# A change to a kernel

A Trainium2 kernel in Tile. Each change is traced through the code before it is run; then its result is given, and at the end why.

## The inputs

The reference program's inputs, by name, type and shape:

~~~text
L0_attn_x: float32 [4, 1024, 256]
L0_attn_norm_scale: float32 [256]
L0_attn_w_in: float32 [256, 1024]
L0_attn_conv_w: float32 [4, 1, 512]
L0_attn_conv_b: float32 [512]
L0_attn_A_log: float32 [512, 16]
L0_attn_D: float32 [512]
L0_attn_w_xproj: float32 [512, 48]
L0_attn_w_dt: float32 [16, 512]
L0_attn_b_dt: float32 [512]
L0_attn_w_out: float32 [512, 256]
L0_ffn_norm_weight: float32 [256]
L0_ffn_router_w: float32 [8, 256]
L0_ffn_sw1: float32 [256, 1024]
L0_ffn_sb1: float32 [1024]
L0_ffn_sw2: float32 [1024, 256]
L0_ffn_sb2: float32 [256]
L0_ffn_ew1: float32 [8, 256, 1024]
L0_ffn_eb1: float32 [8, 1024]
L0_ffn_ew2: float32 [8, 1024, 256]
L0_ffn_eb2: float32 [8, 256]
~~~

## The kernel

This version passes the check below.

~~~python
from contextlib import ExitStack
import concourse.bass as bass
import concourse.tile as tile
from concourse import mybir
from concourse.masks import make_identity
from concourse._compat import with_exitstack
F32 = mybir.dt.float32
AF = mybir.ActivationFunctionType
ALU = mybir.AluOpType
AX = mybir.AxisListType
P = 128
NSEQ, SEQ, D = 4, 1024, 256
DI = 2 * D
N = 16
R = 16
K = 4
H = 1024
E = 8
TOPK = 2
TC = 512
NCH = SEQ // TC
TT = TC // P
KD = D // P
KB = DI // P
HB = H // P
QUAD = 32
NPROJ = 4 * QUAD
CW, CB, CD, CDT, CA = 0, K, K + 1, K + 2, K + 3
NCHAN = K + 3 + N
SHARED = E
BS = P
GROUP = NSEQ * NCH
NGROUP = NSEQ * NCH // GROUP
CAP = GROUP * TC
FULL = TC * TOPK // BS
BLOCKS = [FULL * k + FULL - (E - 1) for k in range(GROUP - 1)] + [FULL * GROUP + E - 1]
BLOCKS = [after - (BLOCKS[k - 1] if k else 0) for k, after in enumerate(BLOCKS)]
NB = max(BLOCKS)
WEIGHT, TOKEN, W = D, D + 1, D + 2
NS = NB * BS + E * CAP
I32, U32 = mybir.dt.int32, mybir.dt.uint32
BF16 = mybir.dt.bfloat16
@with_exitstack
def mamba_moe_kernel(
    ctx: ExitStack,
    tc: tile.TileContext,
    x: bass.AP,
    norms: bass.AP,
    w_in: bass.AP,
    chan: bass.AP,
    w_xproj: bass.AP,
    w_dt: bass.AP,
    w_out: bass.AP,
    router: bass.AP,
    b1: bass.AP,
    b2: bass.AP,
    sw1: bass.AP,
    sw2: bass.AP,
    ew1: bass.AP,
    ew2: bass.AP,
    out: bass.AP,
):
    nc = tc.nc
    const = ctx.enter_context(tc.tile_pool(name="const", bufs=1))
    small = ctx.enter_context(tc.tile_pool(name="small", bufs=2))
    one = ctx.enter_context(tc.tile_pool(name="one", bufs=1))
    two = ctx.enter_context(tc.tile_pool(name="two", bufs=2))
    wide = ctx.enter_context(tc.tile_pool(name="wide", bufs=3))
    hid = ctx.enter_context(tc.tile_pool(name="hid", bufs=4))
    dram = ctx.enter_context(tc.tile_pool(name="dram", bufs=2, space=bass.MemoryType.DRAM))
    ps_mix = ctx.enter_context(tc.tile_pool(name="ps_mix", bufs=3, space=bass.MemoryType.PSUM))
    ps_da = ctx.enter_context(tc.tile_pool(name="ps_da", bufs=2, space=bass.MemoryType.PSUM))
    ps_up = ctx.enter_context(tc.tile_pool(name="ps_up", bufs=2, space=bass.MemoryType.PSUM))
    ps_dn = ctx.enter_context(tc.tile_pool(name="ps_dn", bufs=1, space=bass.MemoryType.PSUM))
    def load_x(b, c):
        t = two.tile([P, TT, D], F32, tag="x", name=f"x_{b}_{c}", bufs=3)
        nc.sync.dma_start(t, x[b, c * TC : (c + 1) * TC, :].rearrange("(t p) d -> p t d", p=P))
        return t
    first_x = load_x(0, 0)
    norms_sb = const.tile([P, 2, KD], F32, tag="norms", name="norms_sb")
    nc.sync.dma_start(norms_sb, norms)
    w_in_sb = const.tile([P, KD, 2 * DI], F32, tag="w_in", name="w_in_sb")
    for half in (slice(0, DI), slice(DI, 2 * DI)):
        nc.sync.dma_start(w_in_sb[:, :, half], w_in[:, half].rearrange("(k p) m -> p k m", p=P))
    chan_sb = const.tile([P, KB, NCHAN], F32, tag="chan", name="chan_sb")
    nc.sync.dma_start(chan_sb, chan.rearrange("(k p) m -> p k m", p=P))
    w_xp_sb = const.tile([P, KB, NPROJ], F32, tag="w_xp", name="w_xp_sb")
    nc.gpsimd.memset(w_xp_sb[:, :, R:QUAD], 0.0)
    for start, of in ((0, slice(0, R)),) + tuple((q * QUAD, slice(R, R + 2 * N)) for q in (1, 2, 3)):
        part = w_xproj[:, of].rearrange("(k p) m -> p k m", p=P)
        nc.sync.dma_start(w_xp_sb[:, :, start : start + part.shape[2]], part)
    w_dt_sb = const.tile([R, DI], F32, tag="w_dt", name="w_dt_sb")
    nc.sync.dma_start(w_dt_sb, w_dt)
    w_out_sb = const.tile([P, KB, D], F32, tag="w_out", name="w_out_sb")
    nc.sync.dma_start(w_out_sb, w_out.rearrange("(k p) m -> p k m", p=P))
    router_sb = const.tile([P, KD, E], F32, tag="router", name="router_sb")
    nc.sync.dma_start(router_sb, router.rearrange("(k p) e -> p k e", p=P))
    b2_sb = const.tile([E + 1, D], F32, tag="b2", name="b2_sb")
    nc.sync.dma_start(b2_sb, b2)
    ident = const.tile([P, P], F32, tag="ident", name="ident")
    make_identity(nc, ident)
    pick = const.tile([P, QUAD], BF16, tag="pick", name="pick")
    picked = one.tile([P, QUAD], F32, tag="o", name="picked")
    nc.vector.tensor_tensor(
        picked, ident[:, QUAD : 2 * QUAD], ident[:, 2 * QUAD : 3 * QUAD], ALU.add
    )
    nc.vector.tensor_tensor(pick, picked, ident[:, 3 * QUAD :], ALU.add)
    before = const.tile([P, E, E], F32, tag="before", name="before")
    nc.gpsimd.memset(before, 1.0)
    nc.gpsimd.affine_select(
        out=before,
        in_=before,
        pattern=[[1, E], [-1, E]],
        compare_op=ALU.is_gt,
        fill=0.0,
        base=0,
        channel_multiplier=0,
    )
    upper = const.tile([P, P], F32, tag="upper", name="upper")
    ones = const.tile([P, P], F32, tag="ones", name="ones")
    nc.gpsimd.memset(ones, 1.0)
    nc.gpsimd.memset(upper, 1.0)
    nc.gpsimd.affine_select(
        out=upper, in_=upper, pattern=[[1, P]], compare_op=ALU.is_gt, fill=0.0, base=0,
        channel_multiplier=-1,
    )
    count = max(NB, CAP // BS + 1)
    steps_i = one.tile([P, count], I32, tag="o", name="steps_i")
    nc.gpsimd.iota(steps_i, pattern=[[1, count]], base=0, channel_multiplier=0)
    steps = const.tile([P, count], F32, tag="steps", name="steps")
    nc.vector.tensor_copy(steps, steps_i)
    starts = const.tile([P, E], F32, tag="starts", name="starts")
    nc.vector.tensor_scalar(starts, steps[:, 0:E], float(CAP), float(NB * BS), ALU.mult, ALU.add)
    full_at = const.tile([P, CAP // BS + 1], F32, tag="full_at", name="full_at")
    nc.vector.tensor_scalar(full_at, steps[:, 0 : CAP // BS + 1], float(BS), None, ALU.mult)
    a_sb = chan_sb[:, :, CA : CA + N]
    nc.scalar.activation(a_sb, a_sb, AF.Exp)
    nc.vector.tensor_scalar(a_sb, a_sb, -1.0, None, ALU.mult)
    state = const.tile([P, KB, N], F32, tag="state", name="state")
    eps = const.tile([P, 1], F32, tag="eps", name="eps")
    nc.vector.memset(eps, 1e-5)
    halo = const.tile([P, KB, K - 1], F32, tag="halo", name="halo")
    rows_of, sums_of = [], []
    for g in range(NGROUP):
        rows_of.append(dram.tile([NS, W], F32, tag=f"rows{g}", name=f"rows{g}", bufs=1))
        sums_of.append(dram.tile([P + GROUP * TC, D], F32, tag=f"sums{g}", name=f"sums{g}", bufs=1))
    empty = one.tile([P, W], F32, tag="o", name="empty")
    nc.gpsimd.memset(empty, 0.0)
    nc.gpsimd.iota(
        empty[:, TOKEN : TOKEN + 1].bitcast(I32), pattern=[[1, 1]], base=0, channel_multiplier=1
    )
    def fill(g):
        nc.sync.dma_start(sums_of[g][0:P, :], empty[:, 0:D])
        rows = rows_of[g].rearrange("(n p) d -> p n d", p=P)
        for n in range(0, NS // P, 14):
            some = min(14, NS // P - n)
            nc.sync.dma_start(
                rows[:, n : n + some, :], empty.unsqueeze(1).to_broadcast([P, some, W])
            )
            yield
    def rsqrt(v, name):
        shape = list(v.shape)
        half = small.tile(shape, I32, tag="half", name=f"half_{name}")
        nc.vector.tensor_scalar(half, v.bitcast(I32), 1, None, ALU.logical_shift_right)
        y = small.tile(shape, F32, tag="root", name=f"root_{name}")
        nc.vector.tensor_scalar(y.bitcast(I32), half, -1.0, float(0x5F3759DF), ALU.mult, ALU.add)
        t = small.tile(shape, F32, tag="nt", name=f"nt_{name}")
        for _ in range(3):
            nc.gpsimd.tensor_tensor(t, y, y, ALU.mult)
            nc.gpsimd.tensor_tensor(t, t, v, ALU.mult)
            nc.gpsimd.tensor_scalar(t, t, -0.5, 1.5, ALU.mult, ALU.add)
            nc.gpsimd.tensor_tensor(y, y, t, ALU.mult)
        return y
    def stats(src, mv, tiles, name):
        for t in range(tiles.start, tiles.stop):
            st = small.tile([P, 6], F32, tag="bnst", name=f"bnst_{name}_{t}")
            nc.vector.bn_stats(st, src[:, t, :])
            nc.vector.bn_aggr(mv[:, t, :], st)
    def to_channels(hn, which, dst, name):
        for k in range(KD):
            pt = ps_mix.tile([P, TC], F32, tag="mix", name=f"pt_{name}_{k}")
            for t in range(TT):
                nc.tensor.transpose(
                    pt[:, t * P : (t + 1) * P], hn[:, t, k * P : (k + 1) * P], ident
                )
            yield
            nc.scalar.activation(
                dst[:, k, :], pt, AF.Identity, scale=norms_sb[:, which, k : k + 1]
            )
    def scaled(src, scale, mean, dst, name):
        tiles = src.shape[1]
        shift = small.tile([P, tiles], F32, tag="shift", name=f"shift_{name}")
        nc.gpsimd.tensor_tensor(shift, mean, scale, ALU.mult)
        nc.gpsimd.tensor_scalar(shift, shift, -1.0, 0.0, ALU.mult, ALU.add)
        for t in range(tiles):
            nc.scalar.activation(
                dst[:, t, 0:D], src[:, t, :], AF.Identity,
                bias=shift[:, t : t + 1], scale=scale[:, t : t + 1],
            )
    xs_in, gates, scans, channels, routes = {(0, 0): first_x}, {}, {}, {}, {}
    chunks = [(b, c) for b in range(NSEQ) for c in range(NCH)]
    sofar_of, done_of = {}, {}
    def front(b, c):
        s = f"{b}_{c}"
        x_sb = xs_in[b, c]
        hn = two.tile([P, TT, D], F32, tag="rowset", name=f"hn1_{s}")
        ms = small.tile([P, TT], F32, tag="ms", name=f"ms_{s}")
        for t in range(TT):
            nc.scalar.activation(
                hn[:, t, :], x_sb[:, t, :], AF.Square, accum_out=ms[:, t : t + 1]
            )
        nc.scalar.activation(ms, ms, AF.Identity, bias=eps, scale=1.0 / D)
        rstd = rsqrt(ms, f"r1_{s}")
        yield
        yield
        for t in range(TT):
            nc.scalar.activation(
                hn[:, t, :], x_sb[:, t, :], AF.Identity, scale=rstd[:, t : t + 1]
            )
        yield
        hT = one.tile([P, KD, TC], F32, tag="hT", name=f"hT_{s}")
        yield from to_channels(hn, 0, hT, f"n1_{s}")
        yield
        def projected(m):
            pi = ps_mix.tile([P, TC], F32, tag="mix", name=f"pi_{s}_{m}")
            for k in range(KD):
                nc.tensor.matmul(
                    pi, lhsT=w_in_sb[:, k, m * P : (m + 1) * P], rhs=hT[:, k, :],
                    start=(k == 0), stop=(k == KD - 1),
                )
            return pi
        def gate():
            res = one.tile([P, KB, TC], F32, tag="res", name=f"res_{s}")
            for m in range(KB):
                pi = projected(KB + m)
                yield
                nc.scalar.copy(res[:, m, :], pi)
                yield
            gates[b, c] = res
            if (b, c) == chunks[-1]:
                nc.scalar.activation(res, res, AF.Silu)
        xs = two.tile([P, KB, TC], F32, tag="xs", name=f"xs_{s}")
        for k in range(KB):
            pi, xk = projected(k), xs[:, k, :]
            yield
            nc.scalar.activation(
                xk, pi, AF.Identity,
                bias=chan_sb[:, k, CB : CB + 1], scale=chan_sb[:, k, CW + K - 1 : CW + K],
            )
            for back in range(1, K):
                tap = chan_sb[:, k, CW + K - 1 - back : CW + K - back]
                nc.vector.scalar_tensor_tensor(
                    xk[:, back:], pi[:, 0 : TC - back], tap, xk[:, back:], ALU.mult, ALU.add
                )
            if c + 1 < NCH:
                nc.scalar.copy(halo[:, k, :], pi[:, TC - (K - 1) :])
            yield
        if c > 0:
            come = one.tile([P, KB, K - 1], F32, tag="come", name=f"come_{s}")
            part = one.tile([P, KB, K - 1], F32, tag="come1", name=f"come1_{s}")
            for back in range(K - 1, 0, -1):
                to = come if back == K - 1 else part
                nc.gpsimd.tensor_tensor(
                    to[:, :, 0:back], halo[:, :, K - 1 - back :],
                    chan_sb[:, :, CW + K - 1 - back : CW + K - back].to_broadcast([P, KB, back]),
                    ALU.mult,
                )
                if back < K - 1:
                    nc.gpsimd.tensor_tensor(
                        come[:, :, 0:back], come[:, :, 0:back], part[:, :, 0:back], ALU.add
                    )
            nc.gpsimd.tensor_tensor(xs[:, :, 0 : K - 1], xs[:, :, 0 : K - 1], come, ALU.add)
        place = chunks.index((b, c))
        if place:
            gate_before = gates[chunks[place - 1]]
            nc.scalar.activation(gate_before, gate_before, AF.Silu)
        nc.scalar.activation(xs, xs, AF.Silu)
        pp = ps_mix.tile([NPROJ, TC], F32, tag="mix", name=f"pp_{s}")
        for k in range(KB):
            nc.tensor.matmul(
                pp, lhsT=w_xp_sb[:, k, :], rhs=xs[:, k, :], start=(k == 0), stop=(k == KB - 1)
            )
        parts = two.tile([NPROJ, TC], BF16, tag="parts", name=f"parts_{s}")
        yield
        proj = one.tile([R, TC], F32, tag="proj", name=f"proj_{s}")
        nc.scalar.copy(proj, pp[0:R, :])
        nc.scalar.copy(parts, pp)
        left = ps_mix.tile([NPROJ, TC], F32, tag="mix", name=f"left_{s}")
        low = slice(2 * QUAD, NPROJ)
        nc.vector.tensor_tensor(left[low, :], pp[low, :], parts[low, :], ALU.subtract)
        yield
        nc.scalar.copy(parts[low, :], left[low, :])
        low = slice(3 * QUAD, NPROJ)
        nc.vector.tensor_tensor(parts[low, :], left[low, :], parts[low, :], ALU.subtract)
        delta = two.tile([P, KB, TC], F32, tag="delta", name=f"delta_{s}")
        y = two.tile([P, KB, TC], F32, tag="y", name=f"y_{s}")
        for k in range(KB):
            pz = ps_mix.tile([P, TC], F32, tag="mix", name=f"pz_{s}_{k}")
            nc.tensor.matmul(
                pz, lhsT=w_dt_sb[:, k * P : (k + 1) * P], rhs=proj, start=True, stop=True
            )
            yield
            bdt = chan_sb[:, k, CDT : CDT + 1]
            dk = delta[:, k, :]
            e = two.tile([P, TC], F32, tag="e", name=f"e_{s}_{k}")
            nc.scalar.activation(e, pz, AF.Abs, bias=bdt)
            nc.scalar.activation(dk, pz, AF.Relu, bias=bdt)
            nc.scalar.activation(e, e, AF.Exp, scale=-1.0)
            u = ps_mix.tile([P, TC], F32, tag="mix", name=f"u_{s}_{k}")
            nc.scalar.activation(u, e, AF.Identity, bias=1.0)
            nc.scalar.activation(y[:, k, :], e, AF.Identity, bias=1.0)
            yield
            nc.vector.scalar_tensor_tensor(e, u, 1.0, e, ALU.subtract, ALU.subtract)
            nc.gpsimd.tensor_tensor(dk, dk, e, ALU.subtract)
        nc.scalar.activation(y, y, AF.Ln)
        nc.gpsimd.tensor_tensor(delta, delta, y, ALU.add)
        yield
        for k in range(KB):
            nc.scalar.activation(
                y[:, k, :], xs[:, k, :], AF.Identity, scale=chan_sb[:, k, CD : CD + 1]
            )
        nc.gpsimd.tensor_tensor(xs, xs, delta, ALU.mult)
        scans[b, c] = (xs, delta, y, parts, gate)
        yield
    def over_partitions(step, row):
        b, c, n = step
        pb = ps_mix.tile([P, TC], F32, tag="mix", name=f"pb_{b}_{c}_{row}")
        nc.tensor.matmul(
            pb, lhsT=pick[:, row : row + 1].to_broadcast([P, P]), rhs=scans[b, c][3],
            start=True, stop=True,
        )
        return pb
    on_pool = KB - 1
    def inputs(step, pb):
        b, c, n = step
        xs = scans[b, c][0]
        copy = two.tile([P, TC], F32, tag="b", name=f"b_{b}_{c}_{n}")
        nc.scalar.copy(copy, pb)
        hs = wide.tile([P, KB, TC], F32, tag="s", name=f"hs_{b}_{c}_{n}")
        nc.vector.tensor_tensor(
            hs[:, 0:on_pool, :], xs[:, 0:on_pool, :],
            pb.unsqueeze(1).to_broadcast([P, on_pool, TC]), ALU.mult,
        )
        nc.gpsimd.tensor_tensor(hs[:, on_pool, :], xs[:, on_pool, :], copy, ALU.mult)
        return hs
    def scan(step, hs, of):
        b, c, n = step
        delta = scans[b, c][1]
        for k in of:
            da = ps_da.tile([P, TC], F32, tag="da", name=f"da_{b}_{c}_{n}_{k}")
            nc.scalar.activation(
                da, delta[:, k, :], AF.Exp, scale=chan_sb[:, k, CA + n : CA + n + 1]
            )
            nc.vector.tensor_tensor_scan(
                hs[:, k, :], da, hs[:, k, :], 0.0 if c == 0 else state[:, k, n : n + 1],
                ALU.mult, ALU.add,
            )
    def keep(step, hs):
        b, c, n = step
        if c + 1 < NCH:
            nc.scalar.copy(state[:, :, n : n + 1], hs[:, :, TC - 1 : TC])
    def outputs(step, hs, pb):
        b, c, n = step
        y = scans[b, c][2]
        nc.vector.tensor_tensor(hs, hs, pb.unsqueeze(1).to_broadcast([P, KB, TC]), ALU.mult)
        nc.gpsimd.tensor_tensor(y, y, hs, ALU.add)
    def tail(b, c):
        s = f"{b}_{c}"
        g, at = divmod(chunks.index((b, c)), GROUP)
        own_sums = sums_of[g][P + at * TC : P + (at + 1) * TC, :]
        x_sb, res, y = xs_in.pop((b, c)), gates.pop((b, c)), scans.pop((b, c))[2]
        if (b, c) == chunks[-1]:
            for k in range(KB):
                nc.vector.tensor_tensor(y[:, k, :], y[:, k, :], res[:, k, :], ALU.mult)
        else:
            nc.gpsimd.tensor_tensor(y, y, res, ALU.mult)
            for _ in range(3):
                yield
        summed = two.tile([P, TT, D], F32, tag="rowset", name=f"summed_{s}")
        mv = small.tile([P, TT, 2], F32, tag="mv", name=f"mv_{s}")
        for half in range(2):
            po = ps_mix.tile([P, TT // 2, D], F32, tag="mix", name=f"po_{s}_{half}")
            for i in range(TT // 2):
                t = half * TT // 2 + i
                for k in range(KB):
                    nc.tensor.matmul(
                        po[:, i, :], lhsT=y[:, k, t * P : (t + 1) * P], rhs=w_out_sb[:, k, :],
                        start=(k == 0), stop=(k == KB - 1),
                    )
            yield
            two_of = slice(half * TT // 2, (half + 1) * TT // 2)
            nc.vector.scalar_tensor_tensor(
                summed[:, two_of, :], x_sb[:, two_of, :], 2.0, po, ALU.mult, ALU.add
            )
            stats(summed, mv, two_of, s)
            yield
        var = small.tile([P, 2, TT], F32, tag="var", name=f"var_{s}")
        nc.gpsimd.tensor_scalar(var[:, 0, :], mv[:, :, 1], 1.0, 1e-5, ALU.mult, ALU.add)
        nc.gpsimd.tensor_scalar(var[:, 1, :], var[:, 0, :], 1e-8, 0.0, ALU.mult, ALU.add)
        nc.gpsimd.tensor_tensor(var[:, 1, :], var[:, 1, :], mv[:, :, 1], ALU.add)
        rstd = rsqrt(var, f"l1_{s}")
        yield
        hn = one.tile([P, TT, W], F32, tag="hn2", name=f"hn2_{s}")
        nc.gpsimd.iota(
            hn[:, :, TOKEN : TOKEN + 1].bitcast(I32), pattern=[[P, TT], [1, 1]],
            base=P + at * TC, channel_multiplier=1,
        )
        scaled(summed, rstd[:, 1, :], mv[:, :, 0], hn, f"n2_{s}")
        yield
        yield
        x1T = one.tile([P, KD, TC], F32, tag="x1T", name=f"x1T_{s}")
        yield from to_channels(hn, 1, x1T, f"n2_{s}")
        pr = ps_mix.tile([P, TC], F32, tag="mix", name=f"pr_{s}")
        few = [P, TT, E]
        ends_at = [0]
        def part(*shape):
            n = 1
            for d in shape:
                n *= d
            t = pr[:, ends_at[0] : ends_at[0] + n]
            ends_at[0] += n
            return t if len(shape) == 1 else t.rearrange("p (a b) -> p a b", a=shape[0])
        logits, probs2, taken, rank = (part(TT, E) for _ in range(4))
        den, flat = part(TT), part(TT * E * E)
        for t in range(TT):
            for k in range(KD):
                nc.tensor.matmul(
                    logits[:, t, :],
                    lhsT=x1T[:, k, t * P : (t + 1) * P],
                    rhs=router_sb[:, k, :],
                    start=(k == 0), stop=(k == KD - 1),
                )
        scaled(summed, rstd[:, 0, :], mv[:, :, 0], summed, f"l1_{s}")
        nc.scalar.dma_start(own_sums.rearrange("(t p) d -> p t d", p=P), summed)
        yield
        probs = small.tile(few, F32, tag="probs", name=f"probs_{s}")
        nc.scalar.activation(probs, logits, AF.Sigmoid)
        nc.scalar.activation(probs2, logits, AF.Sigmoid)
        full = [P, TT, E, E]
        other = probs2.unsqueeze(2).to_broadcast(full)
        own = probs.unsqueeze(3).to_broadcast(full)
        ahead = one.tile(full, F32, tag="ahead", name=f"ahead_{s}")
        tie = flat.rearrange("p (t e f) -> p t e f", t=TT, e=E)
        nc.vector.tensor_tensor(ahead, other, own, ALU.is_gt)
        nc.vector.tensor_tensor(tie, other, own, ALU.is_equal)
        nc.vector.tensor_tensor(tie, tie, before.unsqueeze(1).to_broadcast(full), ALU.mult)
        nc.vector.tensor_tensor(ahead, tie, ahead, ALU.add)
        nc.vector.tensor_reduce(rank, ahead, AX.X, ALU.add)
        nc.vector.scalar_tensor_tensor(taken, rank, float(TOPK), probs, ALU.is_lt, ALU.mult)
        both = one.tile(few, F32, tag="both", name=f"both_{s}")
        nc.vector.tensor_scalar(both, rank, float(TOPK), None, ALU.is_lt)
        nc.vector.tensor_reduce(den, taken, AX.X, ALU.add)
        rden = small.tile([P, TT], F32, tag="rden", name=f"rden_{s}")
        nc.vector.tensor_scalar(rden, den, 1e-6, None, ALU.add)
        nc.vector.reciprocal(rden, rden)
        comb = one.tile([P, TT, E + 1], F32, tag="comb", name=f"comb_{s}")
        nc.gpsimd.memset(comb[:, :, E : E + 1], 1.0)
        nc.vector.tensor_tensor(
            comb[:, :, 0:E], taken, rden.unsqueeze(2).to_broadcast(few), ALU.mult
        )
        mine = one.tile([P, TOPK, TT, E], F32, tag="mine", name=f"mine_w_{s}")
        for i in range(TOPK):
            nc.vector.scalar_tensor_tensor(
                mine[:, i], rank, float(i), comb[:, :, 0:E], ALU.is_equal, ALU.mult
            )
        weights = one.tile([P, TOPK, TT], F32, tag="weights", name=f"weights_{s}")
        nc.vector.tensor_reduce(weights, mine, AX.X, ALU.add)
        sofar = two.tile([P, TT + 1, E], F32, tag="sofar", name=f"sofar_{s}")
        if at:
            nc.gpsimd.tensor_copy(sofar[:, 0, :], sofar_of[g][:, TT, :])
        else:
            nc.gpsimd.memset(sofar[:, 0, :], 0.0)
        sofar_of[g] = sofar
        for t in range(TT):
            nc.gpsimd.tensor_tensor(sofar[:, t + 1, :], sofar[:, t, :], both[:, t, :], ALU.add)
        yield
        pc = ps_mix.tile([E + 1, TC], F32, tag="mix", name=f"pc_{s}")
        for t in range(TT):
            nc.tensor.transpose(pc[:, t * P : (t + 1) * P], comb[:, t, :], ident)
        combT = one.tile([E + 1, TC], F32, tag="combT", name=f"combT_{s}")
        nc.scalar.copy(combT, pc)
        channels[b, c] = (x1T, combT)
        yield from by_expert(b, c, hn, rank, weights, both, part, flat)
    def by_expert(b, c, hn, rank, weights, both, part, flat):
        s = f"{b}_{c}"
        g, at = divmod(chunks.index((b, c)), GROUP)
        blocks, last_of_group = BLOCKS[at], at == GROUP - 1
        few = [P, TT, E]
        place = part(TT + 1, E)
        nc.tensor.matmul(place, lhsT=ones, rhs=sofar_of[g], start=True, stop=False)
        nc.tensor.matmul(place[:, 0:TT, :], lhsT=upper, rhs=both, start=False, stop=True)
        yield
        counts = place[:, TT, :]
        row = one.tile(few, F32, tag="row", name=f"row_{s}")
        nc.vector.tensor_tensor(
            row, place[:, 0:TT, :], starts.unsqueeze(1).to_broadcast(few), ALU.add
        )
        mine = one.tile([P, TOPK, TT, E], F32, tag="mine", name=f"mine_{s}")
        for i in range(TOPK):
            nc.vector.scalar_tensor_tensor(
                mine[:, i], rank, float(i), row, ALU.is_equal, ALU.mult
            )
        to = two.tile([P, TOPK, TT], I32, tag="to", name=f"to_{s}")
        with nc.allow_low_precision("integers"):
            nc.vector.tensor_reduce(to, mine, AX.X, ALU.add)
        scatters = []
        def scatter(i):
            nc.gpsimd.tensor_copy(hn[:, :, WEIGHT : WEIGHT + 1], weights[:, i, :].unsqueeze(2))
            for t in range(TT):
                ins = nc.gpsimd.indirect_dma_start(
                    rows_of[g][:, :],
                    bass.IndirectOffsetOnAxis(to[:, i, t : t + 1].bitcast(U32), 0),
                    hn[:, t, :], None,
                ).ins
                for other in scatters:
                    tc.declare_no_dep(ins, other, reason="no two choices share a row")
                for other in taken_from[g]:
                    tc.declare_no_dep(ins, other, reason="rows behind those of full blocks")
                scatters.append(ins)
        if not at:
            done_of[g] = one.tile([P, E], F32, tag="done", name=f"done_{g}")
            nc.gpsimd.memset(done_of[g], 0.0)
        done = done_of[g]
        levels = [P, E, CAP // BS]
        over = one.tile(levels, F32, tag="over", name=f"over_{s}")
        level = full_at[:, 0 : CAP // BS] if last_of_group else full_at[:, 1:]
        nc.vector.tensor_tensor(
            over, counts.unsqueeze(2).to_broadcast(levels),
            level.unsqueeze(1).to_broadcast(levels), ALU.is_gt if last_of_group else ALU.is_ge,
        )
        there = one.tile([P, E], F32, tag="there", name=f"there_{s}")
        nc.vector.tensor_reduce(there, over, AX.X, ALU.add)
        nc.gpsimd.tensor_tensor(there, there, done, ALU.subtract)
        ee = one.tile([P, E, E], F32, tag="ee", name=f"ee_{s}")
        nc.gpsimd.tensor_tensor(ee, before, there.unsqueeze(1).to_broadcast([P, E, E]), ALU.mult)
        scatter(0)
        yield
        scatter(1)
        base, ends, first, whose, first_of = part(E), part(E), part(E), part(blocks), part(blocks)
        nc.vector.tensor_reduce(base, ee, AX.X, ALU.add)
        nc.vector.tensor_tensor(ends, base, there, ALU.add)
        be = [P, blocks, E]
        past = one.tile(be, F32, tag="past", name=f"past_{s}")
        of = flat[:, 0 : blocks * E].rearrange("p (a b) -> p a b", a=blocks)
        step = steps[:, 0:blocks]
        nc.vector.tensor_tensor(
            past, step.unsqueeze(2).to_broadcast(be), ends.unsqueeze(1).to_broadcast(be), ALU.is_ge
        )
        nc.vector.tensor_reduce(whose, past, AX.X, ALU.add)
        nc.vector.tensor_tensor(
            of, whose.unsqueeze(2).to_broadcast(be),
            steps[:, 0:E].unsqueeze(1).to_broadcast(be), ALU.is_equal,
        )
        nc.vector.tensor_tensor(first, done, base, ALU.subtract)
        firsts = one.tile([P, E], F32, tag="firsts", name=f"firsts_{s}")
        nc.vector.scalar_tensor_tensor(firsts, first, float(BS), starts, ALU.mult, ALU.add)
        nc.vector.tensor_tensor(of, of, firsts.unsqueeze(1).to_broadcast(be), ALU.mult)
        nc.vector.tensor_reduce(first_of, of, AX.X, ALU.add)
        plan = two.tile([P, 2, blocks], I32, tag="plan", name=f"plan_{s}")
        nc.vector.tensor_scalar(plan[:, 0, :], whose, float(E - 1), None, ALU.min)
        nc.vector.scalar_tensor_tensor(
            plan[:, 1, :], step, float(BS), first_of, ALU.mult, ALU.add
        )
        if not last_of_group:
            nc.vector.tensor_scalar(first, base, -1.0, float(blocks), ALU.mult, ALU.add)
            worked = one.tile([P, E], F32, tag="firsts", name=f"worked_{s}")
            nc.vector.scalar_tensor_tensor(worked, first, 0.0, there, ALU.max, ALU.min)
            nc.gpsimd.tensor_tensor(done, done, worked, ALU.add)
        routes[b, c] = (scatters, plan)
    units = []
    for i, (b, c) in enumerate(chunks):
        units += [(b, c, SHARED, j) for j in range(TC // BS)]
        units += [(b, c, None, j) for j in range(BLOCKS[i % GROUP])]
    half = HB // 2
    last = len(units)
    def ready(u):
        b, c, e, j = units[u]
        return (b, c) in (routes if e is None else channels)
    def group(u):
        return chunks.index(units[u][0:2]) // GROUP
    def key(u):
        b, c, e, j = units[u]
        return b, c, e if e is not None else -1 - j
    held = {}
    def need(u, layer):
        if u >= last:
            return None
        b, c, e, j = units[u]
        if e is None and not ready(u):
            return None
        w = held.setdefault(key(u), {})
        if layer not in w:
            if e is None and not w:
                plan = routes[b, c][1]
                who = nc.sync.value_load(plan[0:1, 0, j : j + 1], min_val=0, max_val=E - 1)
                w["of"] = bass.ds(who, 1)
            shared, routed, k, m = (sw1, ew1, KD, H) if layer == "w1" else (sw2, ew2, HB, D)
            w[layer] = two.tile([P, k, m], F32, tag=layer, name=f"{layer}_{u}")
            if e is None:
                src = routed[w["of"]].rearrange("e (k p) m -> p (e k) m", p=P)
                bias = b1[:, w["of"], :].rearrange("p e k -> p (e k)")
            else:
                src = shared.rearrange("(k p) m -> p k m", p=P)
                bias = b1[:, SHARED, :]
            if layer == "w1":
                w["b"] = small.tile([P, HB], F32, tag="wb", name=f"wb_{u}", bufs=3)
                nc.sync.dma_start(w["b"], bias)
            nc.sync.dma_start(w[layer], src)
        return w[layer]
    blocks_in, rows_in, taken_from = {}, {}, [[] for _ in range(NGROUP)]
    def load_rows(u):
        if u >= last or units[u][2] is not None or u in blocks_in or not ready(u):
            return
        b, c, e, j = units[u]
        g = group(u)
        scatters, plan = routes[b, c]
        first = nc.sync.value_load(plan[0:1, 1, j : j + 1], min_val=0, max_val=NS - BS)
        xb = two.tile([P, W], F32, tag="xb", name=f"xb_{u}", bufs=5)
        ins = nc.sync.dma_start(xb, rows_of[g][bass.ds(first, BS), :]).ins
        for scatter in scatters:
            tc.add_manual_dep(
                ins, scatter.name,
                mybir.DependencyInfo(mybir.DependencyClass.Sync, mybir.DependencyReason.DATA),
                reason="rows of any scatter",
            )
        taken_from[g].append(ins)
        blocks_in[u] = xb
    def rows_T(u):
        if u >= last or u in rows_in or not ready(u):
            return
        b, c, e, j = units[u]
        if e is not None:
            rows_in[u] = channels[b, c][0][:, :, j * BS : (j + 1) * BS]
            return
        load_rows(u)
        xb = blocks_in[u]
        xT = two.tile([P, KD, BS], F32, tag="xT", name=f"xT_{u}")
        pt = ps_up.tile([P, KD, BS], F32, tag="up", name=f"pbt_{u}")
        for k in range(KD):
            nc.tensor.transpose(pt[:, k, :], xb[:, k * P : (k + 1) * P], ident)
        for k in range(KD):
            nc.scalar.activation(
                xT[:, k, :], pt[:, k, :], AF.Identity, scale=norms_sb[:, 1, k : k + 1]
            )
        rows_in[u] = xT
    def up(u, hidden):
        rows_T(u)
        w, xT = need(u, "w1"), rows_in.pop(u)
        wb = held[key(u)]["b"]
        for h in range(2):
            pu = ps_up.tile([P, half, BS], F32, tag="up", name=f"pu_{u}_{h}")
            for i in range(half):
                for k in range(KD):
                    at = (h * half + i) * P
                    nc.tensor.matmul(
                        pu[:, i, :], lhsT=w[:, k, at : at + P], rhs=xT[:, k, :],
                        start=(k == 0), stop=(k == KD - 1),
                    )
            t = hid.tile([P, half, BS], F32, tag="h", name=f"h_{u}_{h}")
            for i in range(half):
                m = h * half + i
                nc.scalar.activation(t[:, i, :], pu[:, i, :], AF.Relu, bias=wb[:, m : m + 1])
            hidden.append(t)
            yield
    shared_rows, pending = {}, []
    def down(u, hidden):
        b, c, e, j = units[u]
        g, at = divmod(chunks.index((b, c)), GROUP)
        w = need(u, "w2")
        pd = ps_dn.tile([P, D], F32, tag="dn", name=f"pd_{u}")
        for h in range(2):
            for i in range(half):
                m = h * half + i
                nc.tensor.matmul(
                    pd, lhsT=hidden[h][:, i, :], rhs=w[:, m, :],
                    start=(m == 0), stop=(m == HB - 1 and e is None),
                )
            yield
        if e is not None:
            nc.tensor.matmul(
                pd, lhsT=channels[b, c][1][:, j * BS : (j + 1) * BS], rhs=b2_sb,
                start=False, stop=True,
            )
            if j % 2 == 0:
                shared_rows[b, c] = one.tile([P, 2, D], F32, tag="rs", name=f"rs_{u}")
            rs = shared_rows[b, c]
            nc.scalar.copy(rs[:, j % 2, :], pd)
            if j % 2:
                first = P + at * TC + (j - 1) * BS
                def add():
                    nc.gpsimd.dma_start(
                        sums_of[g][first : first + 2 * BS, :].rearrange("(t p) d -> p t d", p=P),
                        rs, accum_op=ALU.add,
                    )
                pending.append(add)
            return
        xb = blocks_in.pop(u)
        rb = two.tile([P, D], F32, tag="rb", name=f"rb_{u}", bufs=3)
        nc.scalar.activation(rb, pd, AF.Copy, scale=xb[:, WEIGHT : WEIGHT + 1])
        def add():
            nc.gpsimd.indirect_dma_start(
                sums_of[g][:, :],
                bass.IndirectOffsetOnAxis(xb[:, TOKEN : TOKEN + 1].bitcast(U32), 0),
                rb, None, compute_op=ALU.add,
            )
        pending.append(add)
    def moe():
        while not ready(0):
            yield False
        ahead = []
        for _ in up(0, ahead):
            yield True
        for u in range(last):
            while u + 1 < last and not ready(u + 1):
                while pending:
                    pending.pop(0)()
                yield False
            for v in range(u + 1, u + 3):
                need(v, "w1")
            hidden, ahead = ahead, []
            if u + 1 < last:
                for _ in up(u + 1, ahead):
                    yield True
            need(u + 3, "w1")
            for v in range(u, u + 2):
                need(v, "w2")
            rows_T(u + 2)
            while pending:
                pending.pop(0)()
            for _ in down(u, hidden):
                yield True
            need(u + 2, "w2")
            load_rows(u + 3)
            load_rows(u + 4)
            if units[u][2] is None and units[u][3] == NB - 1:
                done.append(group(u))
        while pending:
            pending.pop(0)()
    def finish(g):
        while pending:
            pending.pop(0)()
        many = 2 * TT
        tags = ["xs", "delta", "y"]
        for i in range(GROUP // 2):
            b, c = chunks[g * GROUP + 2 * i]
            o = two.tile([P, many, D], F32, tag=tags[i % 3], name=f"o_{i}")
            rows = sums_of[g][P + 2 * i * TC : P + 2 * (i + 1) * TC, :]
            nc.sync.dma_start(o, rows.rearrange("(t p) d -> p t d", p=P))
            mv = small.tile([P, many, 2], F32, tag="mv2", name=f"mv2_{i}")
            stats(o, mv, slice(0, many), f"l2_{i}")
            var = small.tile([P, many], F32, tag="var2", name=f"var2_{i}")
            nc.scalar.activation(var, mv[:, :, 1], AF.Identity, bias=eps)
            scaled(o, rsqrt(var, f"l2_{i}"), mv[:, :, 0], o, f"l2_{i}")
            nc.scalar.dma_start(
                out[b, c * TC : c * TC + 2 * TC, :].rearrange("(t p) d -> p t d", p=P), o
            )
            yield
    order = [(b, c, n) for b, c in chunks for n in range(N)]
    done, beside, work = [], [], moe()
    at_once = 2.0
    def advance(count):
        for _ in range(count):
            if not next(work, False):
                return False
        return True
    def side():
        for g in list(beside):
            if next(g, "end") == "end":
                beside.remove(g)
        while done:
            beside.append(finish(done.pop(0)))
    owed = 0.0
    def other_work():
        nonlocal owed
        side()
        owed += at_once
        while owed >= 1.0:
            owed = owed - 1.0 if advance(1) else 0.0
    for _ in front(0, 0):
        pass
    xs_in[0, 1] = load_x(0, 1)
    first, second = range(KB // 2), range(KB // 2, KB)
    hs, late = inputs(order[0], over_partitions(order[0], 0)), None
    for i, step in enumerate(order):
        b, c, n = step
        place = chunks.index((b, c))
        more = i + 1 < len(order)
        if more and n + 1 < N:
            over_b = over_partitions(order[i + 1], n + 1)
        scan(step, hs, first)
        if late is not None:
            outputs(*late)
            if n == 0:
                beside.append(tail(*chunks[place - 1]))
                if place + 1 < len(chunks):
                    xs_in[chunks[place + 1]] = load_x(*chunks[place + 1])
        if n == 1:
            beside.append(scans[b, c][4]())
        if n == 2 and place < NGROUP:
            beside.append(fill(place))
        if n == 2 and place + 1 < len(chunks):
            beside.append(front(*chunks[place + 1]))
        other_work()
        over_c = over_partitions(step, N + n)
        if more and n + 1 == N:
            over_b = over_partitions(order[i + 1], 0)
        scan(step, hs, second)
        keep(step, hs)
        late = (step, hs, over_c)
        if more:
            hs = inputs(order[i + 1], over_b)
        other_work()
    outputs(*late)
    beside.append(tail(*chunks[-1]))
    working = True
    while working or beside or done:
        working = next(work, None) is not None
        advance(1)
        side()
def kernel(**inputs):
    import numpy as np
    import concourse.bacc as bacc
    from concourse.bass_utils import run_bass_kernel_spmd as run
    a = {k: np.asarray(v) for k, v in inputs.items()}
    m = {k[len("L0_attn_") :]: v for k, v in a.items() if k.startswith("L0_attn_")}
    f = {k[len("L0_ffn_") :]: v for k, v in a.items() if k.startswith("L0_ffn_")}
    def column(v):
        return v.reshape(-1, 1)
    arrays = {
        "x": m["x"],
        "norms": np.stack([m["norm_scale"], f["norm_weight"]]).reshape(2, KD, P).transpose(2, 0, 1),
        "w_in": m["w_in"],
        "chan": np.concatenate(
            [
                m["conv_w"].reshape(K, DI).T,
                column(m["conv_b"]),
                column(m["D"]),
                column(m["b_dt"]),
                m["A_log"],
            ],
            axis=1,
        ),
        "w_xproj": m["w_xproj"],
        "w_dt": m["w_dt"],
        "w_out": m["w_out"],
        "router": f["router_w"].T,
        "b1": np.concatenate([f["eb1"], f["sb1"].reshape(1, H)]).reshape(E + 1, HB, P).transpose(2, 0, 1),
        "b2": np.concatenate([f["eb2"], f["sb2"].reshape(1, D)]),
        "sw1": f["sw1"],
        "sw2": f["sw2"],
        "ew1": f["ew1"],
        "ew2": f["ew2"],
    }
    arrays = {f"in_{k}": np.ascontiguousarray(v) for k, v in arrays.items()}
    nc = bacc.Bacc("TRN2", target_bir_lowering=False, num_devices=1)
    args = [
        nc.dram_tensor(k, v.shape, mybir.dt.from_np(v.dtype), kind="ExternalInput").ap()
        for k, v in arrays.items()
    ]
    out = nc.dram_tensor("out", (NSEQ, SEQ, D), F32, kind="ExternalOutput").ap()
    with tile.TileContext(nc) as tc:
        mamba_moe_kernel(tc, *args, out)
    r = run(nc, [arrays], core_ids=[0])
    return r.results[0]["out"]
~~~

## The check

Each version is built for the chip and then run in the instruction-level simulator with its race detector on. The run must end, and the outputs must be finite and agree with the reference within bounds. A version can fail by a data race, a semaphore race, a deadlock, NaN or inf, wrong values, a read of memory that it has not written, or a refusal by the build. The simulator fills memory that was never written with NaN and refuses most reads of bytes that still belong to an earlier tile. Tile gives a tile its slot at its first write; tiles of one tag take their slots in the order in which the code first writes them, while other ready work may be reordered; a deadlock over slots is found when the kernel is built.

## Change 1, to the kernel above

~~~diff
--- before.py
+++ after.py
@@ -211,14 +211,14 @@
             )
         nc.scalar.activation(ms, ms, AF.Identity, bias=eps, scale=1.0 / D)
         rstd = rsqrt(ms, f"r1_{s}")
-        yield
-        yield
+        for _ in range(3):
+            yield
         for t in range(TT):
             nc.scalar.activation(
                 hn[:, t, :], x_sb[:, t, :], AF.Identity, scale=rstd[:, t : t + 1]
             )
         yield
-        hT = one.tile([P, KD, TC], F32, tag="hT", name=f"hT_{s}")
+        hT = two.tile([P, KD, TC], F32, tag="hT", name=f"hT_{s}")
         yield from to_channels(hn, 0, hT, f"n1_{s}")
         yield
         def projected(m):
@@ -270,6 +270,8 @@
                         come[:, :, 0:back], come[:, :, 0:back], part[:, :, 0:back], ALU.add
                     )
             nc.gpsimd.tensor_tensor(xs[:, :, 0 : K - 1], xs[:, :, 0 : K - 1], come, ALU.add)
+            yield
+            yield
         place = chunks.index((b, c))
         if place:
             gate_before = gates[chunks[place - 1]]
@@ -399,7 +401,8 @@
         nc.gpsimd.tensor_scalar(var[:, 1, :], var[:, 0, :], 1e-8, 0.0, ALU.mult, ALU.add)
         nc.gpsimd.tensor_tensor(var[:, 1, :], var[:, 1, :], mv[:, :, 1], ALU.add)
         rstd = rsqrt(var, f"l1_{s}")
-        yield
+        for _ in range(3):
+            yield
         hn = one.tile([P, TT, W], F32, tag="hn2", name=f"hn2_{s}")
         nc.gpsimd.iota(
             hn[:, :, TOKEN : TOKEN + 1].bitcast(I32), pattern=[[P, TT], [1, 1]],
@@ -522,7 +525,7 @@
             nc.gpsimd.memset(done_of[g], 0.0)
         done = done_of[g]
         levels = [P, E, CAP // BS]
-        over = one.tile(levels, F32, tag="over", name=f"over_{s}")
+        over = one.tile(levels, F32, tag="ahead", name=f"over_{s}")
         level = full_at[:, 0 : CAP // BS] if last_of_group else full_at[:, 1:]
         nc.vector.tensor_tensor(
             over, counts.unsqueeze(2).to_broadcast(levels),
@@ -540,7 +543,7 @@
         nc.vector.tensor_reduce(base, ee, AX.X, ALU.add)
         nc.vector.tensor_tensor(ends, base, there, ALU.add)
         be = [P, blocks, E]
-        past = one.tile(be, F32, tag="past", name=f"past_{s}")
+        past = one.tile(be, F32, tag="ahead", name=f"past_{s}")
         of = flat[:, 0 : blocks * E].rearrange("p (a b) -> p a b", a=blocks)
         step = steps[:, 0:blocks]
         nc.vector.tensor_tensor(
@@ -608,6 +611,7 @@
             nc.sync.dma_start(w[layer], src)
         return w[layer]
     blocks_in, rows_in, taken_from = {}, {}, [[] for _ in range(NGROUP)]
+    evictions = []
     def load_rows(u):
         if u >= last or units[u][2] is not None or u in blocks_in or not ready(u):
             return
@@ -638,13 +642,16 @@
         pt = ps_up.tile([P, KD, BS], F32, tag="up", name=f"pbt_{u}")
         for k in range(KD):
             nc.tensor.transpose(pt[:, k, :], xb[:, k * P : (k + 1) * P], ident)
-        for k in range(KD):
-            nc.scalar.activation(
-                xT[:, k, :], pt[:, k, :], AF.Identity, scale=norms_sb[:, 1, k : k + 1]
-            )
+        def evict():
+            for k in range(KD):
+                nc.scalar.activation(
+                    xT[:, k, :], pt[:, k, :], AF.Identity, scale=norms_sb[:, 1, k : k + 1]
+                )
+        evictions.append(evict)
         rows_in[u] = xT
     def up(u, hidden):
         rows_T(u)
+        evict_all()
         w, xT = need(u, "w1"), rows_in.pop(u)
         wb = held[key(u)]["b"]
         for h in range(2):
@@ -656,12 +663,18 @@
                         pu[:, i, :], lhsT=w[:, k, at : at + P], rhs=xT[:, k, :],
                         start=(k == 0), stop=(k == KD - 1),
                     )
-            t = hid.tile([P, half, BS], F32, tag="h", name=f"h_{u}_{h}")
-            for i in range(half):
-                m = h * half + i
-                nc.scalar.activation(t[:, i, :], pu[:, i, :], AF.Relu, bias=wb[:, m : m + 1])
-            hidden.append(t)
-            yield
+            def evict(h=h, pu=pu):
+                t = hid.tile([P, half, BS], F32, tag="h", name=f"h_{u}_{h}")
+                for i in range(half):
+                    m = h * half + i
+                    nc.scalar.activation(t[:, i, :], pu[:, i, :], AF.Relu, bias=wb[:, m : m + 1])
+                hidden.append(t)
+            evictions.append(evict)
+            yield
+            evict_all()
+    def evict_all():
+        while evictions:
+            evictions.pop(0)()
     shared_rows, pending = {}, []
     def down(u, hidden):
         b, c, e, j = units[u]
@@ -676,6 +689,7 @@
                     start=(m == 0), stop=(m == HB - 1 and e is None),
                 )
             yield
+            evict_all()
         if e is not None:
             nc.tensor.matmul(
                 pd, lhsT=channels[b, c][1][:, j * BS : (j + 1) * BS], rhs=b2_sb,
@@ -721,6 +735,7 @@
             if u + 1 < last:
                 for _ in up(u + 1, ahead):
                     yield True
+            evict_all()
             need(u + 3, "w1")
             for v in range(u, u + 2):
                 need(v, "w2")
@@ -757,7 +772,7 @@
             yield
     order = [(b, c, n) for b, c in chunks for n in range(N)]
     done, beside, work = [], [], moe()
-    at_once = 2.0
+    at_once = 0.85
     def advance(count):
         for _ in range(count):
             if not next(work, False):
@@ -772,44 +787,48 @@
     owed = 0.0
     def other_work():
         nonlocal owed
-        side()
         owed += at_once
         while owed >= 1.0:
             owed = owed - 1.0 if advance(1) else 0.0
     for _ in front(0, 0):
         pass
     xs_in[0, 1] = load_x(0, 1)
-    first, second = range(KB // 2), range(KB // 2, KB)
     hs, late = inputs(order[0], over_partitions(order[0], 0)), None
     for i, step in enumerate(order):
         b, c, n = step
         place = chunks.index((b, c))
         more = i + 1 < len(order)
-        if more and n + 1 < N:
-            over_b = over_partitions(order[i + 1], n + 1)
-        scan(step, hs, first)
-        if late is not None:
-            outputs(*late)
-            if n == 0:
-                beside.append(tail(*chunks[place - 1]))
-                if place + 1 < len(chunks):
-                    xs_in[chunks[place + 1]] = load_x(*chunks[place + 1])
-        if n == 1:
-            beside.append(scans[b, c][4]())
-        if n == 2 and place < NGROUP:
-            beside.append(fill(place))
-        if n == 2 and place + 1 < len(chunks):
-            beside.append(front(*chunks[place + 1]))
-        other_work()
-        over_c = over_partitions(step, N + n)
-        if more and n + 1 == N:
-            over_b = over_partitions(order[i + 1], 0)
-        scan(step, hs, second)
-        keep(step, hs)
-        late = (step, hs, over_c)
-        if more:
-            hs = inputs(order[i + 1], over_b)
-        other_work()
+        for k in range(KB):
+            if k == 0 and more and n + 1 < N:
+                over_b = over_partitions(order[i + 1], n + 1)
+            if k == KB // 2:
+                over_c = over_partitions(step, N + n)
+                if more and n + 1 == N:
+                    over_b = over_partitions(order[i + 1], 0)
+            scan(step, hs, [k])
+            if k == 0 and late is not None:
+                keep(*late[0:2])
+            if k == KB // 2 - 1:
+                if late is not None:
+                    outputs(*late)
+                    if n == 0:
+                        beside.append(tail(*chunks[place - 1]))
+                        if place + 1 < len(chunks):
+                            xs_in[chunks[place + 1]] = load_x(*chunks[place + 1])
+                if n == 0 and place + 1 < len(chunks):
+                    beside.append(front(*chunks[place + 1]))
+                if n == 3:
+                    beside.append(scans[b, c][4]())
+                if n == 2 and place < NGROUP:
+                    beside.append(fill(place))
+                side()
+            if k == KB - 1:
+                late = (step, hs, over_c)
+                if more:
+                    hs = inputs(order[i + 1], over_b)
+                side()
+            other_work()
+    keep(*late[0:2])
     outputs(*late)
     beside.append(tail(*chunks[-1]))
     working = True
~~~

### Trace

1. The diff, in order.
- `front`: three yields after `rsqrt` instead of two; `hT` goes from pool `one` to `two`; two yields are added for `c > 0` before the gate's Silu.
- `tail`: three yields after `rsqrt` instead of one.
- `by_expert`: `over` and `past` take tag "ahead" (pool `one`, one slot).
- `rows_T`, `up`: the ScalarE reads of `ps_up` become closures in `evictions`; `evict_all` runs in `up`, `down` and `moe`.
- `at_once` is 0.85, and `other_work` no longer calls `side`.
- Main loop: per `k`; `side()` at k=1 and k=3, `other_work()` at all four; `front` starts at n=0 and `gate` at n=3; `keep` moves to the next step after its k=0 scan.

2. `keep`. Does it save `hs` before `outputs` overwrites it? At k=0: `keep(*late[0:2])`; at k=1: `outputs(*late)`, which multiplies `hs` in place. The copy comes first in code, so Tile orders the multiply after it. State column n is read only at step n of the next chunk. For n=15 of c=0 the copy is emitted at n=0 of c=1, fifteen steps before the read of column 15. The n=0 scan reads column 0, saved long before. At the end c=1, so `keep` does nothing. Closed.

3. Side calls are numbered s = 2n (k=1) and 2n+1 (k=3), so a chunk has s=0..31. `front(p+1)` makes call #j at s=j-1. Yields: 3, then 1 after the scaling, 2 in `to_channels`, 1, 8 in the conv loop: fifteen. For c=0 call #16 (s=15) reads `gates[chunks[place - 1]]`; for c>0 it is #18 (s=17). `gate` starts at s=6 and has eight yields; its ninth call, s=14, sets `gates[b, c] = res`. Is 14 before 15? Yes, by one side call. No KeyError, and Silu follows the fourth copy.

4. Does `front` finish in time? For c>0: `pp` #18, `left` #19, eight yields #20..#27, Ln #28, `scans[b, c] =` in #29, s=28. First use is `over_partitions(order[i + 1], 0)` at n=15, k=2, after s=30. Closed. `xs_in[0, 1]` is loaded before the loop; later `load_x` precedes `front` in the same k=1 block.

5. `hT`. `gate(p)` reads `hT(p)` until s=12, and `front(p+1)` first writes `hT(p+1)` at #6, s=5. With one slot that would be a cycle; the diff gives two. `hT(p+2)` comes a chunk later, after `gate(p)` ended. Other tags: `rowset`: `hn1` s0..s5, `summed` s4..s14, two slots. `root`: front s0..s3, tail s7..s14. `res(p)` is first written at s=7; `res(p-1)` is last read at s=0. `y(p+1)` starts at s=18 or 20; `y(p-1)` is last read at s=5. `x` holds p-1, p, p+1 in three slots. Closed.

6. PSUM tag "mix", three slots. The main loop holds one at a side call and two between calls. Front holds a tile over s=4,5,7,9,11,13, then 17..26 (c>0) or 15..24 (c=0). Gate holds at s=6,8,10,12, alternating with front. Tail holds at s=3,5,12,13, then `pr` from s=14 until #19 at s=18. At s=5 `po` and front's `pt` are both held, so at n=3, k=0 `over_b` is a fourth tile. Deadlock? `over_b` is read only by `inputs` at k=3. The releases it needs are the `summed` op on VectorE, the `hT` activation and `outputs(*late)`; none reads `over_b` or a later mix tile, and ready work may go ahead of the waiting matmul. It is a delay. At s=12 and 13 (tail `pt` with gate or front `pi`) the releases are likewise ScalarE and VectorE reads of data already present.

7. The hardest case: c=0, s=15..16. Live: `pr`, `pp` and, after `outputs(7)`, `over_b`. `pc` asks next, then `left`, and `pp` is freed only by the subtract into `left`. Cycle? `over_b` is freed by `inputs`, which writes hs(9); `wide` has three slots, hs(7), hs(8), hs(9), and hs(6) is finished. So `over_b` goes, `pc` enters, `combT` frees it, `left` enters, `pp` goes. `pr` itself waits on neither. No cycle.

8. `ahead`, `over`, `past`. `ahead` is last read by the `rank` reduce, `over` by the `there` reduce, and `past` is written after `scatter(1)`. Strictly sequential, one slot suffices. Sizes: 4·8·8=256, 8·32=256, at most 22·8=176 floats.

9. Evictions. `def evict(h=h, pu=pu)` binds per half; `u`, `wb`, `hidden` belong to one `up` call, and the list passed as `ahead` is the one filled. After the second yield `evict_all()` runs before `up` ends, so `hidden` has two tiles before `down`. The `xT` closure from `rows_T(u + 2)` runs in `down(u)` after its first yield, before `up(u+2)` reads it; a direct `rows_T` is followed by `evict_all()`. "up": at most two; "h": two for u and two for u+1, four slots. `need(u + 3, "w1")` comes after the Relu reads of wb(u+1), so three `wb` slots hold. `evict_all` is defined before `moe` is advanced.

10. Rate. 4·0.85=3.4 advances per step, 54.4 per chunk; a middle chunk has 4 shared and 8 routed units of four yields, 48. `channels` appears at s=16; the four shared units take about five steps, well before the next tail writes `x1T` (one slot) at s=13. The last chunk's 22 blocks drain in the closing loop. `fill` runs twenty yields from s=4 of place 0, before the scatters of place 1.

11. SBUF bytes per partition, padded to 32: `const` 20448; `one` 25824; `two` 132000 (with `hT` 8192); `wide` 24576; `hid` 8192; `small` 1120. Sum 212160. The Trainium skill's SBUF page leaves about 208 KiB, about 212,800. It fits by about 650 bytes, helped by dropping `over` and `past` (1728). Tight, but closed on that limit. PSUM stays 3+2+2+1 = 8 banks, the eight of the skill's PSUM page.

12. No new operand changes engine legality: the evictions are ScalarE reads of PSUM into SBUF, which the PSUM page allows. No fault was found. Riskiest are the gate's finish one side call before the Silu, closed by step 3; `hT`, closed by `hT = two.tile(...)`; and the margin of about 650 bytes. The forecast is a pass, with residual risk in a build refusal or a slot deadlock.

Verdict before the run: it passes the check (chance of passing: 86 in 100).

### Result

The version passed the check. It also gave the right result on a Trainium2 chip.

## Why change 1 passed

A near version deadlocked:

~~~text
DeadlockException: Deadlock detected!
Tile hn2_0_1_2066 (needed by I-2067, InstIota from kernel.py::407) is waiting for a slot of tag 'hn2' of pool 'one' (bufs=1); all of that tag's slots are held by hn2_0_0_1107.
Tile comb_0_1_2208 (needed by I-2209, InstMemset from kernel.py::460) is waiting for a slot of tag 'comb' of pool 'one' (bufs=1); all of that tag's slots are held by comb_0_0_1250.
Tile hT_0_1_380 (needed by I-401, InstActivation from kernel.py::187) is waiting for a slot of tag 'hT' of pool 'one' (bufs=1); all of that tag's slots are held by hT_0_0_174.
[cut]
~~~

From that version to this one:

~~~diff
--- before.py
+++ after.py
@@ -219,5 +219,5 @@
             )
         yield
-        hT = one.tile([P, KD, TC], F32, tag="hT", name=f"hT_{s}")
+        hT = two.tile([P, KD, TC], F32, tag="hT", name=f"hT_{s}")
         yield from to_channels(hn, 0, hT, f"n1_{s}")
         yield
@@ -526,5 +526,5 @@
         done = done_of[g]
         levels = [P, E, CAP // BS]
-        over = one.tile(levels, F32, tag="over", name=f"over_{s}")
+        over = one.tile(levels, F32, tag="ahead", name=f"over_{s}")
         level = full_at[:, 0 : CAP // BS] if last_of_group else full_at[:, 1:]
         nc.vector.tensor_tensor(
@@ -544,5 +544,5 @@
         nc.vector.tensor_tensor(ends, base, there, ALU.add)
         be = [P, blocks, E]
-        past = one.tile(be, F32, tag="past", name=f"past_{s}")
+        past = one.tile(be, F32, tag="ahead", name=f"past_{s}")
         of = flat[:, 0 : blocks * E].rearrange("p (a b) -> p a b", a=blocks)
         step = steps[:, 0:blocks]
~~~

The weak point is `hT`. `front` now starts at n = 0 and `gate` at n = 3. Counting two side calls per step, `front(p+1)` first writes its `hT` at side call 5, while `gate(p)` still reads `hT(p)` at calls 6, 8, 10 and 12. `hT = two.tile(...)` gives the new tile its own slot.

The near version keeps `hT = one.tile(...)`, and its message names the pair: `hT_0_1_380`, needed by an `InstActivation`, waits while `hT_0_0_174` holds the only slot. That slot frees only after the remaining gate matmuls. They likely cannot go first, because tiles of one tag get slots in first-write order: from call 8 on, gate's `pi` tiles come behind front's `pt` and `pi` in "mix", and those need the new `hT`. The printed part shows no "mix" line. The waits on `hn2` and `comb` are likely downstream.

The kernel before the change also had one slot. There `gate` started at n = 1 and `front` at n = 2, so gate's last `projected` ran at call 8, ahead of front's first `hT` write in that same call.

The rule comes from the code and the message: a one-slot tile must have all its reads free to run before its successor's first write.

The trace in hindsight. The forecast was right. Step 5 decided it: "With one slot that would be a cycle; the diff gives two", with the write at call 5 and the reads until call 12, both of which recount. It states the cycle without the "mix" order that likely closes it. Step 11's sum recounts exactly: 212160 bytes, about 650 under about 212,800. The result settles the doubts of steps 6 and 7 about a fourth "mix" tile, and of step 11 about space.

To carry over. When generators that share a one-slot tile are started at new steps, count the calls: if the successor's first write now comes before the last read of the old tile, check whether those reads also queue for slots behind the successor's work.
